# A change to a kernel

A Trainium2 kernel in raw Bass. Each change is traced through the code before it is run; then its result is given, and at the end why.

## The inputs

The reference program's inputs, by name, type and shape:

~~~text
L0_attn_x: float32 [4, 1024, 128]
L0_attn_qkv_w: float32 [384, 128]
L0_attn_temperature: float32 [16, 1, 1]
L0_attn_proj_w: float32 [128, 128]
L0_attn_proj_b: float32 [128]
L0_ffn_weight_q: int8 [128, 128]
L0_ffn_weight_scale: float32 [128]
L0_ffn_bias: float32 [128]
L1_attn_Wq: float32 [128, 128]
L1_attn_Wk: float32 [128, 128]
L1_attn_Wv: float32 [128, 128]
L1_attn_q_gamma: float32 [8]
L1_attn_q_beta: float32 [8]
L1_attn_k_gamma: float32 [8]
L1_attn_k_beta: float32 [8]
L1_attn_Wo: float32 [128, 128]
L1_attn_bo: float32 [128]
L1_ffn_w_gate: int32 [384, 128]
L1_ffn_w_up: int32 [384, 128]
L1_ffn_w_down: int32 [128, 384]
~~~

## The kernel

This version passes the check below. Parts that the changes do not touch are left out, as marked.

~~~python
from contextlib import ExitStack
import numpy as np
import concourse.bass as bass
from concourse import mybir
ALU = mybir.AluOpType
ACT = mybir.ActivationFunctionType
AX = mybir.AxisListType
F32 = mybir.dt.float32
F32R = mybir.dt.float32r
BF16 = mybir.dt.bfloat16
I32 = mybir.dt.int32
I8 = mybir.dt.int8
P = 128
B, S, C = 4, 1024, 128
H, D = 16, 8
GH = 4
GB = H // GH
HR = P // GH
HALF = 512
NH2 = S // HALF
KT = S // P
TC = HALF // P
NCH = B * S // HALF
HID = 384
NJ = HID // P
PARTS = 2
PRODUCTS = PARTS * PARTS
SLOTS = 3
PS = 6
KB = 3
VB = 3
YA = 4
ACC, SIDE = 6, 7
# ... lines 34 to 40 left out
PASSES = [(layer, c // NH2, c % NH2, g) for layer, c in CHUNKS for g in range(GB)]
NP = len(PASSES)
# ... lines 43 to 50 left out
STEPS = []
FIRST, LAST_STEP = [], []
for p_, (layer_, b_, qh_, g_) in enumerate(PASSES):
# ... lines 54 to 58 left out
NS = len(STEPS)
# ... lines 60 to 65 left out
LN_UNITS = [("dve", "ln_stats", 0, 1.3), ("dve", "ln_aggr", 0, 1.2), ("dve", "ln_rs1", 0, 1.0),
            ("dve", "ln_rs2", 0, 1.2), ("dve", "ln_out", 0, 1.0)]
PREP = [("pe", "qkv", t, 0.6) for t in range(TC)] + \
# ... lines 69 to 79 left out
LAST = [("dve", "bias", 0, 0.7), ("pe", "attnT", 0, 0.7), ("pe", "proj", 0, 0.8)] + LN_UNITS + [("pe", "normT", 0, 1.5)] + \
       [("pe", w, j, 0.8) for j in range(NJ) for w in ("gate", "up")] + \
# ... lines 82 to 92 stand in the diff
        at.append(at[-1] + act_time(s) + (0.6 if STEPS[s][6] else 0.0))
    at += [at[-1] + 2.0, at[-1] + 4.0]
    jobs = []
    for c in range(2, NCH):
        after = first_slot(passes_of(0, c // NH2 * NH2 - NH2 - 1)[-1]) + 3 if c >= 2 * NH2 else 0
        jobs.append(dict(name="prep", c=c, after=after, due=first_slot(passes_of(0, c // NH2 * NH2)[0]) - 4))
    for c in range(NCH):
        after = LAST_STEP[passes_of(0, c)[-1]] + 4
        jobs.append(dict(name="mid", c=c, after=after, due=min(first_slot(passes_of(1, c)[0]) - 4, after + 28)))
    for c in range(NCH - 1):
        after = LAST_STEP[passes_of(1, c)[-1]] + 4
        jobs.append(dict(name="last", c=c, after=after, due=min(after + 32, NS)))
    jobs.append(dict(name="consts", c=0, after=3, due=16))
    for j in jobs:
# ... lines 107 to 122 stand in the diff
        done = False
        for p in range(NP):
            if LAST_STEP[p] + 3 == s:
                out[s].append((None, p, "pe", "turn", p))
                dve, lag, done = max(dve, at[s + 1] + 1.0) + 0.7, lag + 0.75, True
        for j in live:
            if done or not started(j):
# ... lines 130 to 135 stand in the diff
            out[s].append((j["name"], j["c"], e, what, k))
            j["n"] += 1
# ... lines 138 to 150 left out
                j["ready"] = dve
    for j in jobs:
# ... lines 153 to 166 stand in the diff
FILL = number_fills()
def slot_of(name, c, what, k):
    for s, items in enumerate(SIDE_ORDER):
# ... lines 170 to 176 stand in the diff
        if p >= GB:
            for c in range(b * NH2, b * NH2 + (NH2 if layer == 0 else qh + 1)):
# ... lines 179 to 184 stand in the diff
check_order()
class Chain:
    def __init__(self, eng, sem):
        self.eng, self.sem, self.n = eng, sem, 0
    def step(self, ins):
        self.n += 1
        ins.then_inc(self.sem, 1)
        return self.n
    def need(self):
        self.eng.wait_ge(self.sem, self.n)
    def link(self, ins):
        self.step(ins)
        self.need()
def bc(ap, shape):
    return ap.to_broadcast(shape)
# ... lines 200 to 203 left out
    ch.link(v.scalar_tensor_tensor(out=t, in0=y, scalar=-0.5, in1=y, op0=ALU.mult, op1=ALU.mult))
    ch.link(v.tensor_tensor(t, t, x, ALU.mult))
    ch.link(v.scalar_tensor_tensor(out=y, in0=t, scalar=1.5, in1=y, op0=ALU.add, op1=ALU.mult))
# ... lines 207 to 210 left out
def program(nc, a, ctx):
    sb = lambda n, s, d: ctx.enter_context(nc.sbuf_tensor(n, s, d))
    sem = lambda n: ctx.enter_context(nc.semaphore(n))
    parts_dram = nc.dram_tensor("parts_scratch", (2, 2, B, GB * P, S), F32, kind="Internal").ap()
    shift_dram = nc.dram_tensor("shift_scratch", (GH * PARTS, HALF), F32, kind="Internal").ap()
    x_all = sb("x_all", [P, NCH, TC, C], F32)
    ya = sb("ya", [P, YA, TC, C], F32)
    v_all = sb("v_all", [P, 2, 2, KT, C], F32)
    w_qkv = sb("w_qkv", [P, 2, 3 * C], F32)
# ... lines 220 to 223 left out
    w_hid = sb("w_hid", [P, 2, HID], F32R)
    w_down = sb("w_down", [P, HID], F32)
    vecs = sb("vecs", [P, 4, C], F32)
    temp = sb("temp", [P, H], F32)
    gb = sb("gb", [P, 2, 2, D], F32)
# ... lines 229 to 231 left out
    ident = sb("ident", [P, P], F32)
    ident_b = sb("ident_b", [P, P], BF16)
    q_st = sb("q_st", [P, KB, HALF], F32R)
    k_st = sb("k_st", [P, KB, S], F32R)
    v_st = sb("v_st", [P, VB, KT, GH, HR], F32)
# ... lines 237 to 241 left out
    future = sb("future", [P, P], F32)
    row_max = sb("row_max", [P, GH, TC], F32)
    shift_parts = sb("shift_parts", [P, 4, GH, PARTS, TC], F32R)
# ... lines 245 to 251 stand in the diff
            "qkv": sb(f"{name}_qkv", [P, TC, 3 * C], F32), "sq": sb(f"{name}_sq", [P, TC, 2 * C], F32),
            "qk": sb(f"{name}_qk", [P, TC, 2 * C], F32), "st": sb(f"{name}_st", [P, 3, TC * 32], F32),
            "part": sb(f"{name}_part", [P, 2, PARTS, HALF], F32R),
        }
    tok = {}
    for name in ("mid", "last"):
        tok[name] = {
            "st": sb(f"{name}_tok", [P, 7, 2 * TC], F32), "bn": sb(f"{name}_bn", [P, TC, 6], F32),
            "y1": sb(f"{name}_y1", [P, TC, C], F32), "y2": sb(f"{name}_y2", [P, TC, C], F32),
            "yT": sb(f"{name}_yT", [P, HALF], F32),
        }
    yTp = sb("yTp", [P, PARTS, HALF], F32R)
    cst = sb("cst", [P, 3, 2 * H], F32)
    yo = sb("yo", [P, TC, C], F32)
    xq = sb("xq", [P, TC, C], BF16)
# ... lines 267 to 279 stand in the diff
    v_in, more_v_in = sem("v_in"), sem("more_v_in")
    scores_ready = sem("scores_ready")
    probs_ready = sem("probs_ready")
    masked = sem("masked")
    sums_ready = sem("sums_ready")
# ... lines 285 to 290 stand in the diff
    qk_ready = named("qk_ready")
    parts_ready = named("parts_ready")
    parts_out = named("parts_out")
    own = {n: sem(f"{n}_own") for n in ("prep", "mid", "last", "turn")}
    xq_ready = sem("xq_ready")
    attn_ready, norm_ready = {n: sem(f"{n}_attn") for n in tok}, {n: sem(f"{n}_norm") for n in tok}
    tanh_ready, out_ready, y_out = sem("tanh_ready"), sem("out_ready"), sem("y_out")
    row_scores, row_read, shift_made = sem("row_scores"), sem("row_read"), sem("shift_made")
    shiftT_ps, shift_copied, shift_own = sem("shiftT_ps"), sem("shift_copied"), sem("shift_own")
# ... lines 300 to 307 stand in the diff
        return b * NH2 + (NH2 if layer == 0 else qh + 1)
    block = ctx.enter_context(nc.Block())
# ... lines 310 to 318 stand in the diff
        def load_rows(p):
            layer, b, qh, g = PASSES[p]
            sp.wait_ge(parts_out[layer_job[layer]], 16 * NOUT * chunks_needed(layer, b, qh))
            if p >= KB:
                sp.wait_ge(scores_ready, 2 * FIRST[p - KB + 1])
# ... lines 324 to 326 left out
        def store_parts(name, c, u):
            sp.wait_ge(parts_ready[name], c * 2 + (2 - u))
            view = parts_dram[layer_job.index(name), u, c // NH2].rearrange("(r y) s -> r y s", y=PRODUCTS)
# ... lines 330 to 355 stand in the diff
                         (w_hid_i[:, 1, :], a["w_up"]),
                         (w_hid_i[:, 2, :].rearrange("p (j c) -> p j c", j=NJ),
                          a["w_down"].rearrange("(j p) c -> p j c", p=P)),
                         (vecs[:, 0, :], a["b_proj"].partition_broadcast(P)),
                         (vecs[:, 1, :], a["s_ffn"].partition_broadcast(P)),
                         (vecs[:, 2, :], a["b_ffn"].partition_broadcast(P)),
# ... lines 362 to 372 stand in the diff
        far_scores = sp.value_load(far_any[0:1, 0:1], min_val=0, max_val=1)
        def shift_rows(p):
            sp.wait_ge(shift_copied, p + 1)
            sp.dma_start(shift_dram.rearrange("r (t q) -> (r t) q", q=P), shiftT[:]).then_inc(shift_out, 16)
            sp.wait_ge(shift_out, p * 16 + 16)
# ... lines 378 to 380 left out
        todo = [(first_slot(p), 0, "shifts", p, None) for p in range(NP)]
# ... lines 382 to 387 left out
        for name in job:
            for c in range(2 if name == "prep" else 0, NCH):
# ... lines 390 to 396 stand in the diff
                if what == "shifts":
                    if shifted:
# ... lines 399 to 411 left out
        sp.wait_ge(y_out, 16 * NCH)
        for name in job:
            sp.wait_ge(parts_out[name], 16 * NOUT * NCH)
    @block.gpsimd
    def _(pool):
        g_ = nc.gpsimd
        g_.memset(ident[:], 0.0).then_inc(pool_consts, 1)
# ... lines 419 to 435 stand in the diff
                                  .rearrange("p t (h d) -> p t h d", d=D))
        def load_v(p):
            layer, b, qh, g = PASSES[p]
            if p >= VB:
                pool.wait_ge(sums_ready, FIRST[p - VB + 1])
            pool.wait_ge(v_stored[layer_job[layer]], chunks_needed(layer, b, qh))
            copy_v(p, slice(0, keys_of(layer, qh) // P)).then_inc(v_in, 1)
        def mask(s):
            for pr in range(2):
                k = 2 * s + pr
                pool.wait_ge(probs_ready, k + 1)
                block_ = probs[:, k % PS, :, 0:P]
                g_.affine_select(out=block_, in_=block_, compare_op=ALU.is_ge, fill=0.0, base=0,
# ... lines 449 to 462 stand in the diff
        todo = [(s + 1, 0, "mask", s) for s in range(NS) if STEPS[s][4]]
        for p in range(1, NP):
# ... lines 465 to 470 left out
        todo.sort(key=lambda x: x[:2])
        for _, _, what, n in todo:
# ... lines 473 to 478 left out
    @block.scalar
    def _(act):
# ... lines 481 to 486 stand in the diff
                act.wait_ge(side_filled, FILL[None, p - 2, "turn", p - 2] + 1)
            nc.scalar.activation(oT[:, p % 2, :], acc, ACT.Copy).then_inc(sums_copied, 1)
        for s in range(NS):
            p, kt, lo, w, m, first, last = STEPS[s]
# ... lines 491 to 505 left out
            if STEPS[s - 2][6]:
                copy_sums(STEPS[s - 2][0])
# ... lines 508 to 513 stand in the diff
        def turn4(src, dst, idn):
# ... lines 515 to 521 stand in the diff
            if what == "turn":
                pe.wait_ge(sums_copied, k + 1)
                last_ = turn4(lambda t: oT[:, k % 2, t * P:(t + 1) * P], side, ident)
            elif what == "attnT":
                if name == "mid" and c == 0:
                    pe.wait_ge(late_consts, 1)
# ... lines 528 to 538 stand in the diff
                last_ = turn4(lambda t: xq[:, t, :], side_b, ident_b)
            elif what == "ffn":
# ... lines 541 to 555 stand in the diff
                               start=(n == 0), stop=(n == PARTS - 1))
            elif what == "down":
                for j in range(NJ):
                    last_ = mm(side[:, k * P:(k + 1) * P], hT[:, j, k * P:(k + 1) * P],
                               w_down[:, j * P:(j + 1) * P], start=(j == 0), stop=(j == NJ - 1))
            last_.then_inc(side_filled, 1)
# ... lines 562 to 572 stand in the diff
                h = k % 2 * 2 + e
                row = slice(h * HR, (h + 1) * HR)
                last_ = mm(slot(k)[:, e, 0:w], k_st[row, p % KB, kt * P:(kt + 1) * P],
# ... lines 576 to 580 left out
        def sums(s):
# ... lines 582 to 596 left out
            last_.then_inc(sums_ready, 1)
        def shifts(p):
            layer, b, qh, g = PASSES[p]
            k = 2 * FIRST[p]
# ... lines 601 to 607 stand in the diff
                if p * NR + r >= 2:
# ... lines 609 to 611 left out
                for kh in range(-(-keys // HALF)):
                    w = min(HALF, keys - kh * HALF)
                    last_ = mm(ps[:, 2 * (r % 2) + kh, 0:w], q_st[row, p % KB, t * P:(t + 1) * P],
                               k_st[row, p % KB, kh * HALF:kh * HALF + w], start=True, stop=True)
                last_.then_inc(row_scores, 1)
# ... lines 617 to 633 stand in the diff
                for k in (2 * s + 3, 2 * s + 4):
# ... lines 635 to 652 left out
    def _(dve):
        v = nc.vector
        tt, ts, stt = v.tensor_tensor, v.tensor_scalar, v.scalar_tensor_tensor
        chain = {n: Chain(dve, own[n]) for n in own}
# ... lines 657 to 663 stand in the diff
            ch.link(ts(gb[:, :, 0, :], gb[:, :, 0, :], float(D) ** -0.5, None, ALU.mult))
# ... lines 665 to 711 left out
        side_t = side.rearrange("p (t c) -> p t c", t=TC)
        def layernorm(name, what, src, dst):
            ch, s_, bn = chain[name], tok[name]["st"], tok[name]["bn"]
            if what == "ln_stats":
                for t in range(TC):
                    ch.step(v.bn_stats(bn[:, t, :], src[:, t, :]))
                ch.need()
            elif what == "ln_aggr":
                for t in range(TC):
                    ch.step(v.bn_aggr(s_[:, 0, 2 * t:2 * t + 2], bn[:, t, :]))
                ch.need()
                mv = s_[:, 0, :].rearrange("p (t a) -> p t a", a=2)
                ch.link(ts(s_[:, 1, 0:TC], mv[:, :, 1], LN_EPS, None, ALU.add))
            elif what == "ln_rs1":
                rsqrt_begin(v, ch, s_[:, 2, 0:TC], s_[:, 1, 0:TC], s_[:, 3, 0:TC])
                rsqrt_newton(v, ch, s_[:, 2, 0:TC], s_[:, 1, 0:TC], s_[:, 3, 0:TC])
            elif what == "ln_rs2":
                for _ in range(2):
                    rsqrt_newton(v, ch, s_[:, 2, 0:TC], s_[:, 1, 0:TC], s_[:, 3, 0:TC])
            else:
                for t in range(TC):
                    ch.step(ts(dst[:, t, :], src[:, t, :], s_[:, 0, 2 * t:2 * t + 1], s_[:, 2, t:t + 1],
# ... lines 734 to 740 stand in the diff
                by = lambda x: x.rearrange("p t (u c) -> p t u c", c=C)
                per = lambda k: s_[:, k, 0:n].rearrange("p (t u) -> p t u", u=2)
                wide = [P, TC, 2, C]
            else:
                by = lambda x: x.rearrange("p t (h d) -> p t h d", d=D)
                per = lambda k: s_[:, k, 0:n].rearrange("p (t h) -> p t h", t=TC)
                wide = [P, TC, 2 * H, D]
            by_u = lambda x: x.rearrange("p t (u h d) -> p t u h d", u=2, d=D)
            table = lambda k, d: bc(rot[:, k, tiles_of(c), :, d].unsqueeze(3), [P, TC, 2, H, d.stop - d.start])
            if what == "square":
                ch.link(tt(sq[:], qk, qk, ALU.mult))
            elif what == "norms":
                ch.link(v.tensor_reduce(per(0), by(sq[:]), AX.X, ALU.add))
            elif what == "rs1":
                if name == "prep":
                    ch.link(ts(s_[:, 0, 0:n], s_[:, 0, 0:n], 1e-24, None, ALU.max))
                else:
                    ch.link(ts(s_[:, 0, 0:n], s_[:, 0, 0:n], 1.0 / D, LN_EPS, ALU.mult, ALU.add))
                rsqrt_begin(v, ch, s_[:, 1, 0:n], s_[:, 0, 0:n], s_[:, 2, 0:n])
                rsqrt_newton(v, ch, s_[:, 1, 0:n], s_[:, 0, 0:n], s_[:, 2, 0:n])
            elif what == "rs2":
                for _ in range(2):
# ... lines 763 to 768 stand in the diff
                dve.sem_inc(qk_ready[name], 1)
            elif what == "rope0":
                ch.link(tt(by_u(sq[:]), by_u(qk), table(0, slice(0, D)), ALU.mult))
            elif what == "rope1":
                for k in range(2):
                    d = slice(k * (D // 2), (k + 1) * (D // 2))
                    ch.step(tt(by_u(out[:])[:, :, :, :, d], by_u(qk)[:, :, :, :, 1 - k::2], table(1, d), ALU.mult))
                ch.need()
            elif what == "rope2":
# ... lines 778 to 810 stand in the diff
                    ch.link(ts(xs, amax, 1e-6, 1.0 / 127, ALU.max, ALU.mult))
# ... lines 812 to 816 left out
                elif what == "round":
                    ch.link(ts(y2[:], y2[:], -128.0, MAGIC, ALU.max, ALU.add))
                    ch.link(ts(xq[:], y2[:], -MAGIC, None, ALU.add))
                    dve.sem_inc(xq_ready, 1)
                elif what == "ffn_bias":
# ... lines 822 to 828 stand in the diff
            if what == "turn":
# ... lines 830 to 833 left out
                tt(out.rearrange("p t (h d) -> p t h d", d=D), got_[:, :, :, 0:D],
                   bc(rd[:].unsqueeze(3), [P, TC, GH, D]), ALU.mult).then_inc(side_read, 1)
                if g == GB - 1:
# ... lines 837 to 851 stand in the diff
                for t in range(TC):
                    op = stt(out=y2[:, t, :], in0=side_t[:, t, :], scalar=xs[:, t:t + 1], in1=vecs[:, 1, :],
                             op0=ALU.mult, op1=ALU.mult)
                    op.then_inc(side_read, 1) if t == TC - 1 else ch.step(op)
                ch.need()
                got()
# ... lines 858 to 871 stand in the diff
                dve.sem_inc(parts_ready[name], 1)
            elif what == "gate":
                dve.wait_ge(tanh_ready, c * NJ + (k + 1))
                stt(out=th[:], in0=th[:], scalar=1.0, in1=side, op0=ALU.add,
                    op1=ALU.mult).then_inc(side_read, 1)
                got()
            elif what == "up":
# ... lines 879 to 885 stand in the diff
            layer, b, qh, g = PASSES[p]
            ch = shift_chain
            if p == 0:
                dve.wait_ge(pool_consts, POOL_CONSTS + 1)
# ... lines 890 to 901 left out
            tt(shift_parts[:, 0, :, 1, :], m, shift_parts[:, 0, :, 0, :].bitcast(F32),
               ALU.subtract).then_inc(shift_made, 1)
            dve.wait_ge(shiftT_ps, p + 1)
            ch.link(v.tensor_copy(shiftT[:], ps[0:GH * PARTS * TC, 4, 0:P]))
            dve.sem_inc(shift_copied, 1)
        def units(items):
# ... lines 908 to 916 stand in the diff
                units(FIRST_KEYS)
# ... lines 918 to 928 left out
        for n, ch in chain.items():
# ... lines 930 to 968 left out
~~~

## The check

Each version is built for the chip and then run in the instruction-level simulator with its race detector on. The run must end, and the outputs must be finite and agree with the reference within bounds. A version can fail by a data race, a semaphore race, a deadlock, NaN or inf, wrong values, a read of memory that it has not written, or a refusal by the build. The simulator fills memory that was never written with NaN and refuses most reads of bytes that still belong to an earlier tile. The race detector takes semaphore waits and drains, with what follows from them, as order. Queue order serves between TensorE's matmuls and transposes, except in the row-tile case below; on another engine it does not order a compute instruction's write after an earlier compute instruction's read, whatever the distance. It also counts as data races, when nothing orders them, two engines on one PSUM bank and 32-partition quadrant, reads included; two matmuls from different row tiles of one tiling mode into one bank and quadrant; and two Pool instructions in which different Q7 cores both read or both write the same 16 partitions, the cores being counted from each operand's start partition. A wait on an engine's compute instruction covers its earlier compute instructions. Most reads of SBUF or PSUM bytes last written under another tensor's name are refused, padding included.

## Change 1, to the kernel above

~~~diff
--- before.py
+++ after.py
@@ -82,11 +82,19 @@
        [("pe", "down", t, 0.3) for t in range(TC)] + \
        [(e, n + "_y" if n == "ln_out" else n, k, t) for e, n, k, t in LN_UNITS]
 CONSTS = [("dve", "weights", 0, 2.0), ("dve", "centre", 0, 2.0), ("dve", "rot", 0, 2.0), ("dve", "rot", 1, 2.0)]
+LAST_END = LAST[:LAST.index(("pe", "gate", 0, 0.8))] + [("pe", "gates", 0, 0.0)] + \
+           [("pe", "downs", 0, 0.0)] + [(e, n + "_y" if n == "ln_out" else n, k, t) for e, n, k, t in LN_UNITS[1:]]
 UNITS = {"prep": PREP, "mid": MID, "last": LAST, "consts": CONSTS}
+def lane(name, c):
+    return "mid" if (name, c) == ("last", NCH - 2) else name
+def norm_number(name, c):
+    return c + 1 if name == "mid" or c < NCH - 2 else NCH + 1 if c == NCH - 2 else NCH - 1
 def act_time(s):
     return 2 * (0.117 + 2 * STEPS[s][3] * 0.00083)
 def pe_time(s):
     return 0.45 + 1.1 * STEPS[s][3] / HALF
+FIRST_KEYS = [("prep", 1, "pe", "qkT", 1), ("prep", 1, "dve", "scale_q", 0), ("prep", 1, "dve", "temp", 0),
+              ("prep", 1, "pe", "qkT", 0)]
 def side_order():
     at = [0.0]
     for s in range(NS):
@@ -107,16 +115,16 @@
         j.update(n=0, ready=0.0)
     jobs.sort(key=lambda j: (j["due"], j["c"]))
     out = [[] for _ in range(NS + 1)]
-    out[0].append(("prep", 1, "pe", "qkT", 1))
-    out[1].append(("prep", 1, "pe", "qkT", 0))
+    out[0] += FIRST_KEYS[:1]
+    out[1] += FIRST_KEYS[1:]
     turns = [LAST_STEP[p] + 3 for p in range(NP)]
     dve, lag, held = at[3], 0.0, 0
     for s in range(2, NS + 1):
         lag = min(max(0.0, lag + (pe_time(s) if s < NS else 1.0) - (at[s + 1] - at[s])), 1.0)
         running = {}
         for j in jobs:
-            if j["n"] < len(UNITS[j["name"]]) and (j["name"] not in running):
-                running[j["name"]] = j
+            if j["n"] < len(UNITS[j["name"]]) and lane(j["name"], j["c"]) not in running:
+                running[lane(j["name"], j["c"])] = j
         live = sorted(running.values(), key=lambda j: (j["due"], j["c"]))
         unit = lambda j: UNITS[j["name"]][j["n"]]
         started = lambda j: j["after"] <= s or (unit(j)[1] == "bias" and j["after"] - 12 <= s)
@@ -130,6 +138,9 @@
                 continue
             e, what, k, cost = unit(j)
             if e != "pe" or j["ready"] > at[s + 1] + 0.8 or s < held or what == "gate" and s + 1 in turns:
+                continue
+            if lane(j["name"], c := j["c"]) == "mid" and j["name"] == "last" and what in ("normT", "gate") and \
+                    any(x["name"] == "last" and x["c"] < c and "down" in [u[1] for u in UNITS["last"][x["n"]:]] for x in jobs):
                 continue
             if lag > 0.8 and j["due"] - s > sum(2.0 if u[0] == "pe" else 0.7 for u in UNITS[j["name"]][j["n"]:]):
                 continue
@@ -153,14 +164,29 @@
         j["left"] = UNITS[j["name"]][j["n"]:]
     return out, jobs
 SIDE_ORDER, JOBS = side_order()
-FIRST_KEYS = [("prep", 1, "pe", "qkT", 1), ("prep", 1, "pe", "qkT", 0)]
-HEAD_ORDER = [("prep", 0, *u[:3]) for u in PREP] + [("prep", 1, *u[:3]) for u in PREP[:-2]]
-END_ORDER = [(j["name"], j["c"], *u[:3]) for j in sorted(JOBS, key=lambda j: j["c"]) for u in j["left"]]
-END_ORDER += [(None, NP - 1, "pe", "turn", NP - 1)] + [("last", NCH - 1, *u[:3]) for u in LAST]
+LEFT = [(j["name"], j["c"], *u[:3]) for j in sorted(JOBS, key=lambda j: j["c"]) for u in j["left"]]
+END = [(None, NP - 1, "pe", "turn", NP - 1)] + [("last", NCH - 1, *u[:3]) for u in LAST_END]
+assert all(x[:2] == ("last", NCH - 2) for x in LEFT), LEFT
+def merged(a, b):
+    def groups(x):
+        out = [[]]
+        for u in x:
+            if u[2] == "pe" or not out[-1]:
+                out.append([])
+            out[-1].append(u)
+        return [g for g in out if g]
+    out, a, b = [], groups(a), groups(b)
+    while a or b:
+        for x in (a, b):
+            if x:
+                out += x.pop(0)
+    return out
+N_END = [x[3] for x in END].index("gates")
+END_ORDER = merged(LEFT, END[:N_END]) + END[N_END:]
 def number_fills():
     out, n = {}, 0
-    for name, c, e, what, k in HEAD_ORDER + [x for items in SIDE_ORDER for x in items] + END_ORDER:
-        if e == "pe":
+    for name, c, e, what, k in [x for items in SIDE_ORDER for x in items] + END_ORDER:
+        if e == "pe" and what not in ("gates", "downs"):
             out[name, c, what, k] = n
             n += 1
     return out
@@ -170,7 +196,7 @@
         for x in items:
             if (x[0], x[1], x[3], x[4]) == (name, c, what, k):
                 return s
-    return -1 if name == "prep" and c < 2 else NS + 1
+    return -1 if name == "prep" and c < 2 else NS + 1 + [(x[0], x[1], x[3], x[4]) for x in END_ORDER].index((name, c, what, k)) / 1000
 def check_order():
     for p, (layer, b, qh, g) in enumerate(PASSES):
         job = ("prep", "mid")[layer]
@@ -179,6 +205,8 @@
                 assert slot_of(job, c, "qkT", 0) < first_slot(p) - 1, (p, c)
         for c in range((b + 2) * NH2, min((b + 3) * NH2, NCH)):
             assert slot_of(job, c, "qkv", TC - 1) > max(FIRST[p - VB + 1], 0) + 3 if p >= VB else True, (p, c)
+    outs = [slot_of("last", c, "ln_out_y", 0) for c in range(NCH)]
+    assert outs == sorted(outs), outs
     for n, (layer, c) in enumerate(CHUNKS[:-YA]):
         turn = slot_of(None, (n + YA) * GB, "turn", (n + YA) * GB)
         assert slot_of(("mid", "last")[layer], c, "attnT", 0) < turn, (layer, c)
@@ -245,7 +273,9 @@
     shiftT = sb("shiftT", [GH * PARTS * TC, P], F32)
     shift_st = sb("shift_st", [P, HALF], F32R)
     ones_st = sb("ones_st", [P, P], F32R)
-    xT = sb("xT", [P, HALF], F32)
+    xT = sb("xT", [P, 2, HALF], F32)
+    warm = sb("warm", [P, HALF], BF16)
+    squares = sb("squares", [P, C], F32)
     job = {}
     for name in ("prep", "mid"):
         job[name] = {
@@ -267,13 +297,14 @@
     xqT = sb("xqT", [P, HALF], BF16)
     hT = sb("hT", [P, NJ, HALF], F32)
     th = sb("th", [P, HALF], F32)
+    th_end = sb("th_end", [P, NJ - 1, HALF], F32)
     ps = ctx.enter_context(nc.psum_tensor("ps", [P, 8, HALF], F32))
     acc, side = ps[:, ACC, :], ps[:, SIDE, :]
     side_b = side.bitcast(BF16)[:, 0:HALF]
     def slot(k):
         q = k % SLOTS
         return ps[:, 2 * q:2 * q + 2, :]
-    w_in, late_in = sem("w_in"), sem("late_in")
+    w_in, small_in, late_in = sem("w_in"), sem("small_in"), sem("late_in")
     pool_consts, flags_made, late_consts = sem("pool_consts"), sem("flags_made"), sem("late_consts")
     rows_in = [sem(f"rows_in{n}") for n in range(KB)]
     more_rows_in = sem("more_rows_in")
@@ -285,6 +316,8 @@
     sums_copied = sem("sums_copied")
     side_filled, side_read = sem("side_filled"), sem("side_read")
     x_in = sem("x_in")
+    warm_ready, head_qkv, norms_ready = sem("warm_ready"), sem("head_qkv"), sem("norms_ready")
+    head_turned, end_filled, h_ready, end_down = sem("head_turned"), sem("end_filled"), sem("h_ready"), sem("end_down")
     named = lambda what: {n: sem(f"{n}_{what}") for n in job}
     qkv_copied = named("qkv_copied")
     v_stored = named("v_stored")
@@ -300,8 +333,11 @@
     shift_out, shift_in = sem("shift_out"), sem("shift_in")
     NOUT = 2 * PARTS
     POOL_CONSTS = 10
+    WARM = 10
     NLATE = 12 + NCH
     layer_job = ("prep", "mid")
+    buffers = lambda name, c: job["mid" if (name, c) == ("prep", 1) else name]
+    th_of = lambda j: th[:] if j == 0 else th_end[:, j - 1, :]
     tiles_of = lambda c: slice((c % NH2) * TC, (c % NH2 + 1) * TC)
     ya_of = lambda layer, c: ya[:, CHUNKS.index((layer, c)) % YA]
     def chunks_needed(layer, b, qh):
@@ -310,9 +346,9 @@
     @block.sync
     def _(sp):
         def load_x(c):
-            if c > 0:
-                sp.wait_ge(qkv_copied["prep"], c)
-            sp.dma_start(xT[:], a["xT"][:, c * HALF:(c + 1) * HALF]).then_inc(x_in, 16)
+            if c >= 2:
+                sp.wait_ge(qkv_copied["prep"], c - 1)
+            sp.dma_start(xT[:, c % 2, :], a["xT"][:, c * HALF:(c + 1) * HALF]).then_inc(x_in, 16)
         def rows(p, u, dst, cols, done):
             layer, b, qh, g = PASSES[p]
             sp.dma_start(dst.bitcast(F32), parts_dram[layer, u, b, g * P:(g + 1) * P, cols]).then_inc(done, 16)
@@ -330,26 +366,14 @@
             for p in range(PARTS):
                 y = slice(p, PRODUCTS, PARTS) if u else slice(p * PARTS, (p + 1) * PARTS)
                 sp.dma_start(view[:, y, (c % NH2) * HALF:(c % NH2 + 1) * HALF],
-                             bc(job[name]["part"][:, u, p, :].bitcast(F32).unsqueeze(1), [P, PARTS, HALF])
+                             bc(buffers(name, c)["part"][:, u, p, :].bitcast(F32).unsqueeze(1), [P, PARTS, HALF])
                              ).then_inc(parts_out[name], 16)
         def store_out(c):
             sp.wait_ge(out_ready, c + 1)
             sp.dma_start(a["out"][c * HALF:(c + 1) * HALF, :].rearrange("(t p) c -> p t c", p=P), yo[:]).then_inc(y_out, 16)
         sp.dma_start(w_qkv[:, 0, :], a["w0_qkv"]).then_inc(w_in, 16)
         load_x(0)
-        for dst, src in ((temp[:], a["temp"].partition_broadcast(P)),
-                         (gb[:, 0, 0, :], a["q_gamma"].partition_broadcast(P)),
-                         (gb[:, 0, 1, :], a["k_gamma"].partition_broadcast(P)),
-                         (gb[:, 1, 0, :], a["q_beta"].partition_broadcast(P)),
-                         (gb[:, 1, 1, :], a["k_beta"].partition_broadcast(P))):
-            sp.dma_start(dst, src).then_inc(w_in, 16)
         load_x(1)
-        store_parts("prep", 0, 1)
-        store_parts("prep", 0, 0)
-        sp.wait_ge(parts_out["prep"], 16 * NOUT)
-        rows(0, 1, k_st[:, 0, 0:HALF], slice(0, HALF), rows_in[0])
-        rows(0, 0, q_st[:, 0, :], slice(0, HALF), rows_in[0])
-        load_x(2)
         for dst, src in ((w_qkv[:, 1, :], a["w1_qkv"]),
                          (w_out[:, 0, :], a["w0_proj"]), (w_out[:, 1, :], a["w1_out"]),
                          (w_ffn8[:], a["w0_ffn"]), (w_hid_i[:, 0, :], a["w_gate"]),
@@ -362,11 +386,23 @@
                          (vecs[:, 3, :], a["b_out"].partition_broadcast(P)),
                          (rope[:].rearrange("p t a d -> p t (a d)"), a["rope"].rearrange("(t p) a -> p t a", p=P))):
             sp.dma_start(dst, src).then_inc(late_in, 16)
+        load_x(2)
+        sp.wait_ge(parts_ready["prep"], 1)
+        for y in range(PRODUCTS):
+            sp.dma_start(k_st[y:P:PRODUCTS, 0, 0:HALF].bitcast(F32),
+                         job["prep"]["part"][0:P // PRODUCTS, 1, y % PARTS, :].bitcast(F32)).then_inc(rows_in[0], 16)
+        store_parts("prep", 0, 1)
+        store_parts("prep", 0, 0)
+        sp.wait_ge(parts_ready["prep"], 3)
+        for y in range(PRODUCTS):
+            sp.dma_start(k_st[y:P:PRODUCTS, 0, HALF:S].bitcast(F32),
+                         job["mid"]["part"][0:P // PRODUCTS, 1, y % PARTS, :].bitcast(F32)).then_inc(more_rows_in, 16)
         store_parts("prep", 1, 1)
-        sp.wait_ge(parts_out["prep"], 16 * (NOUT + PARTS))
-        rows(0, 1, k_st[:, 0, HALF:S], slice(HALF, S), more_rows_in)
+        for c in range(2):
+            sp.dma_start(x_all[:, c, :, :], a["x"][c * HALF:(c + 1) * HALF, :]
+                         .rearrange("(t p) c -> p t c", p=P)).then_inc(late_in, 16)
         store_parts("prep", 1, 0)
-        for c in range(NCH):
+        for c in range(2, NCH):
             sp.dma_start(x_all[:, c, :, :], a["x"][c * HALF:(c + 1) * HALF, :]
                          .rearrange("(t p) c -> p t c", p=P)).then_inc(late_in, 16)
         sp.wait_ge(flags_made, 1)
@@ -390,7 +426,7 @@
                 for u in (1, 0):
                     todo.append((slot_of(name, c, "qkT", u) + 1, 1, name, c, u))
         for c in range(NCH):
-            todo.append((slot_of("last", c, "ln_out_y", 0) + 1, 4, "out", c, None))
+            todo.append((slot_of("last", c, "ln_out_y", 0) + (1 if c < NCH - 2 else 0.0005), 4, "out", c, None))
         todo.sort(key=lambda x: x[:2])
         def steps(shifted):
             for _, _, what, n, u in todo:
@@ -419,17 +455,13 @@
         pool.wait_ge(pool_consts, 1)
         g_.affine_select(out=ident[:], in_=ident[:], compare_op=ALU.not_equal, fill=1.0, base=0,
                          pattern=[[-1, P]], channel_multiplier=1).then_inc(pool_consts, 1)
-        g_.memset(future[:], 0.0).then_inc(pool_consts, 1)
         g_.memset(v_st[:, 0], 0.0).then_inc(pool_consts, 1)
-        pool.wait_ge(pool_consts, 4)
-        g_.affine_select(out=future[:], in_=future[:], compare_op=ALU.is_ge, fill=-1e38, base=0,
-                         pattern=[[-1, P]], channel_multiplier=1).then_inc(pool_consts, 1)
+        pool.wait_ge(pool_consts, 3)
         g_.memset(v_st[:, 0, :, :, D:D + 1], 1.0).then_inc(pool_consts, 1)
-        g_.tensor_copy(ident_b[:], ident[:]).then_inc(pool_consts, 1)
         def store_v(name, c):
             pool.wait_ge(qkv_copied[name], c + 1)
             g_.tensor_copy(v_all[:, layer_job.index(name), c // NH2 % 2, tiles_of(c), :],
-                           job[name]["qkv"][:, :, 2 * C:3 * C]).then_inc(v_stored[name], 1)
+                           buffers(name, c)["qkv"][:, :, 2 * C:3 * C]).then_inc(v_stored[name], 1)
         def copy_v(p, t):
             layer, b, qh, g = PASSES[p]
             return g_.tensor_copy(v_st[:, p % VB, t, :, 0:D], v_all[:, layer, b % 2, t, g * GH * D:(g + 1) * GH * D]
@@ -449,14 +481,18 @@
                                  pattern=[[0, 2], [1, P]], channel_multiplier=-1).then_inc(masked, 1)
         store_v("prep", 0)
         pool.wait_ge(v_stored["prep"], 1)
-        pool.wait_ge(pool_consts, 7)
+        pool.wait_ge(pool_consts, 4)
         copy_v(0, slice(0, TC)).then_inc(v_in, 1)
-        g_.memset(v_st[:, 1:VB], 0.0).then_inc(pool_consts, 1)
-        pool.wait_ge(pool_consts, 8)
-        g_.memset(v_st[:, 1:VB, :, :, D:D + 1], 1.0).then_inc(pool_consts, 1)
         store_v("prep", 1)
         pool.wait_ge(v_stored["prep"], 2)
         copy_v(0, slice(TC, KT)).then_inc(more_v_in, 1)
+        g_.memset(v_st[:, 1:VB], 0.0).then_inc(pool_consts, 1)
+        g_.memset(future[:], 0.0).then_inc(pool_consts, 1)
+        pool.wait_ge(pool_consts, 6)
+        g_.memset(v_st[:, 1:VB, :, :, D:D + 1], 1.0).then_inc(pool_consts, 1)
+        g_.affine_select(out=future[:], in_=future[:], compare_op=ALU.is_ge, fill=-1e38, base=0,
+                         pattern=[[-1, P]], channel_multiplier=1).then_inc(pool_consts, 1)
+        g_.tensor_copy(ident_b[:], ident[:]).then_inc(pool_consts, 1)
         pool.wait_ge(pool_consts, 9)
         g_.memset(shift_parts[:].bitcast(F32), 0.0).then_inc(pool_consts, 1)
         g_.memset(ones_st[:].bitcast(F32), 1.0).then_inc(pool_consts, 1)
@@ -481,6 +517,32 @@
         def tanh(c, j):
             act.wait_ge(side_filled, FILL["last", c, "gate", j] + 1)
             nc.scalar.activation(th[:], side, ACT.Tanh, scale=0.5 / 127).then_inc(tanh_ready, 1)
+        def head():
+            for dst, src in ((temp[:], a["temp"].partition_broadcast(P)),
+                             (gb[:, 0, 0, :], a["q_gamma"].partition_broadcast(P)),
+                             (gb[:, 0, 1, :], a["k_gamma"].partition_broadcast(P)),
+                             (gb[:, 1, 0, :], a["q_beta"].partition_broadcast(P)),
+                             (gb[:, 1, 1, :], a["k_beta"].partition_broadcast(P))):
+                act.dma_start(dst, src).then_inc(small_in, 16)
+            done = 0
+            for c in range(2):
+                j = buffers("prep", c)
+                for t in range(TC):
+                    act.wait_ge(head_qkv, c * TC + t + 1)
+                    bank = ps[:, c * TC + t, 0:3 * C]
+                    for u in range(2):
+                        if done:
+                            act.wait_ge(norms_ready, done)
+                        nc.scalar.activation(squares[:], bank[:, u * C:(u + 1) * C], ACT.Square,
+                                             accum_out=j["st"][:, 0, 2 * t + u:2 * t + u + 1]).then_inc(norms_ready, 1)
+                        done += 1
+                    copied = nc.scalar.activation(j["qkv"][:, t, :], bank, ACT.Copy)
+                copied.then_inc(qkv_copied["prep"], 1)
+            act.wait_ge(parts_ready["prep"], 2)
+            for y in range(PRODUCTS):
+                act.dma_start(q_st[y:P:PRODUCTS, 0, :].bitcast(F32),
+                              job["prep"]["part"][0:P // PRODUCTS, 0, y // PARTS, :].bitcast(F32)).then_inc(rows_in[0], 16)
+        head()
         def copy_sums(p):
             act.wait_ge(sums_ready, LAST_STEP[p] + 1)
             if p >= 2:
@@ -508,6 +570,9 @@
         for name, c, e, what, j in END_ORDER:
             if what == "gate":
                 tanh(c, j)
+        for j in range(NJ):
+            act.wait_ge(end_filled, 2 * j + 1)
+            nc.scalar.activation(th_of(j), ps[:, 2 * j, :], ACT.Tanh, scale=0.5 / 127).then_inc(tanh_ready, 1)
     @block.tensor
     def _(pe):
         mm, tp = nc.tensor.matmul, nc.tensor.transpose
@@ -515,7 +580,27 @@
             for t in range(TC):
                 last_ = tp(dst[:, t * P:(t + 1) * P], src(t), idn[:])
             return last_
+        def gates():
+            pe.wait_ge(norm_ready["last"], norm_number("last", NCH - 1))
+            pe.wait_ge(probs_ready, 2 * NS)
+            for j in range(NJ):
+                for u in range(2):
+                    for n in range(PARTS):
+                        last_ = mm(ps[:, 2 * j + u, :], w_hid[:, u, j * P:(j + 1) * P], yTp[:, n, :],
+                                   start=(n == 0), stop=(n == PARTS - 1))
+                    last_.then_inc(end_filled, 1)
+        def downs():
+            pe.wait_ge(h_ready, NJ)
+            for t in range(TC):
+                for j in range(NJ):
+                    last_ = mm(ps[:, t, 0:P], hT[:, j, t * P:(t + 1) * P], w_down[:, j * P:(j + 1) * P],
+                               start=(j == 0), stop=(j == NJ - 1))
+                last_.then_inc(end_down, 1)
         def stage(name, c, what, k):
+            if what == "gates":
+                return gates()
+            if what == "downs":
+                return downs()
             fill = FILL[name, c, what, k]
             if fill:
                 pe.wait_ge(side_read, fill)
@@ -528,11 +613,11 @@
                 pe.wait_ge(attn_ready[name], c + 1)
                 last_ = turn4(lambda t: ya_of(0 if name == "mid" else 1, c)[:, t, :], side, ident)
             elif what == "normT":
-                pe.wait_ge(norm_ready[name], c + 1)
-                last_ = turn4(lambda t: x_all[:, c, t, :] if name == "mid" else tok[name]["y1"][:, t, :], side, ident)
+                pe.wait_ge(norm_ready[lane(name, c)], norm_number(name, c))
+                last_ = turn4(lambda t: x_all[:, c, t, :] if name == "mid" else tok[lane(name, c)]["y1"][:, t, :], side, ident)
             elif what == "proj":
                 for t in range(TC):
-                    last_ = mm(side[:, t * P:(t + 1) * P], tok[name]["yT"][:, t * P:(t + 1) * P],
+                    last_ = mm(side[:, t * P:(t + 1) * P], tok[lane(name, c)]["yT"][:, t * P:(t + 1) * P],
                                w_out[:, 0 if name == "mid" else 1, :], start=True, stop=True)
             elif what == "xqT":
                 pe.wait_ge(xq_ready, c + 1)
@@ -541,15 +626,14 @@
                 for t in range(TC):
                     last_ = mm(side[:, t * P:(t + 1) * P], xqT[:, t * P:(t + 1) * P], w_ffn[:], start=True, stop=True)
             elif what == "qkv":
-                src = xT if name == "prep" else tok[name]["yT"]
+                src = xT[:, c % 2] if name == "prep" else tok[name]["yT"]
                 if name == "prep" and k == 0:
                     pe.wait_ge(x_in, c * 16 + 16)
                 last_ = mm(side[:, 0:3 * C], src[:, k * P:(k + 1) * P], w_qkv[:, 0 if name == "prep" else 1, :],
                            start=True, stop=True)
             elif what == "qkT":
-                if k == 1:
-                    pe.wait_ge(qk_ready[name], c + 1)
-                last_ = turn4(lambda t: job[name]["qk"][:, t, k * C:(k + 1) * C], side, ident)
+                pe.wait_ge(qk_ready[name], 2 * c + 2 - k)
+                last_ = turn4(lambda t: buffers(name, c)["qk"][:, t, k * C:(k + 1) * C], side, ident)
             elif what in ("gate", "up"):
                 for n in range(PARTS):
                     last_ = mm(side, w_hid[:, 0 if what == "gate" else 1, k * P:(k + 1) * P], yTp[:, n, :],
@@ -562,11 +646,11 @@
         def scores(k, shifted):
             p, kt, lo, w, m, first, last = STEPS[k // 2]
             if k % 2 == 0 and first:
-                pe.wait_ge(rows_in[p % KB], 32 * (p // KB + 1))
+                pe.wait_ge(rows_in[p % KB], 32 * (p // KB + 1) + (32 * PRODUCTS - 32 if p % KB == 0 else 0))
                 if shifted:
                     shifts(p)
             if k % 2 == 0 and p == 0 and kt == TC:
-                pe.wait_ge(more_rows_in, 16)
+                pe.wait_ge(more_rows_in, 16 * PRODUCTS)
             if k >= SLOTS:
                 pe.wait_ge(probs_ready, k - SLOTS + 1)
             for e in range(2):
@@ -601,7 +685,7 @@
             if k:
                 pe.wait_ge(probs_ready, k)
             if p == 0:
-                pe.wait_ge(more_rows_in, 16)
+                pe.wait_ge(more_rows_in, 16 * PRODUCTS)
                 pe.wait_ge(pool_consts, POOL_CONSTS + 1)
             for r in range(NR):
                 h, t = divmod(r, TC)
@@ -617,17 +701,29 @@
             pe.wait_ge(shift_made, p + 1)
             tp(ps[:, 4, 0:P], shift_parts[:].bitcast(F32).rearrange("p z h a t -> p (z h a t)"), ident[:]).then_inc(shiftT_ps, 1)
             pe.wait_ge(shift_in, 64 * (p + 1))
+        pe.wait_ge(warm_ready, 1)
+        for n in range(WARM):
+            mm(ps[:, SIDE, :], warm[:, 0:P], warm[:], start=True, stop=True)
+        pe.wait_ge(w_in, 16)
+        for c in range(2):
+            pe.wait_ge(x_in, 16 * (c + 1))
+            for t in range(TC):
+                mm(ps[:, c * TC + t, 0:3 * C], xT[:, c, t * P:(t + 1) * P], w_qkv[:, 0, :],
+                   start=True, stop=True).then_inc(head_qkv, 1)
         pe.wait_ge(pool_consts, 2)
-        pe.wait_ge(w_in, 16 * 6)
-        for name, c, e, what, k in HEAD_ORDER:
-            if e == "pe":
-                stage(name, c, what, k)
+        pe.wait_ge(qkv_copied["prep"], 1)
+        for u in (1, 0):
+            pe.wait_ge(qk_ready["prep"], 2 - u)
+            turn4(lambda t: job["prep"]["qk"][:, t, u * C:(u + 1) * C], ps[:, u, :], ident).then_inc(head_turned, 1)
+        pe.wait_ge(qkv_copied["prep"], 2)
         pe.wait_ge(flags_made, 1)
         far_scores = pe.value_load(far_any[0:1, 0:1], min_val=0, max_val=1)
         def steps(shifted):
             if shifted:
                 for name, c, e, what, k in FIRST_KEYS:
-                    stage(name, c, what, k)
+                    if e == "pe":
+                        stage(name, c, what, k)
+            pe.wait_ge(parts_ready["prep"], 2)
             for k in range(SLOTS):
                 scores(k, shifted)
             for s in range(NS + 1):
@@ -657,7 +753,8 @@
         cc = Chain(dve, sem("consts_own"))
         shift_chain = Chain(dve, shift_own)
         def first_consts():
-            dve.wait_ge(w_in, 16 * 6)
+            v.memset(warm[:], 0.0).then_inc(warm_ready, 1)
+            dve.wait_ge(small_in, 16 * 5)
             ch = cc
             ch.link(v.reciprocal(temp[:], temp[:]))
             ch.link(ts(tfac[:], bc(temp[:].unsqueeze(2), [P, H, D]), 1.0 / D, None, ALU.mult))
@@ -734,7 +831,7 @@
                                ALU.subtract, ALU.mult))
                 ch.need()
         def rows_norm(name, c, what):
-            j, ch = job[name], chain[name]
+            j, ch = buffers(name, c), chain[name]
             qk, sq, out, s_ = j["qkv"][:, :, 0:2 * C], j["sq"], j["qk"], j["st"]
             n = TC * (2 if name == "prep" else 2 * H)
             if name == "prep":
@@ -763,6 +860,14 @@
                     rsqrt_newton(v, ch, s_[:, 1, 0:n], s_[:, 0, 0:n], s_[:, 2, 0:n])
             elif what == "scale":
                 ch.link(tt(by(out[:] if name == "prep" else qk), by(qk), bc(per(1).unsqueeze(3), wide), ALU.mult))
+                if name == "prep":
+                    dve.sem_inc(qk_ready[name], 1)
+            elif what in ("scale_q", "scale_k"):
+                u = 0 if what == "scale_q" else 1
+                ch.link(tt(out[:, :, u * C:(u + 1) * C], qk[:, :, u * C:(u + 1) * C],
+                           bc(per(1)[:, :, u].unsqueeze(2), [P, TC, C]), ALU.mult))
+                if u:
+                    dve.sem_inc(qk_ready[name], 1)
             elif what == "temp":
                 ch.link(tt(out[:, :, 0:C], out[:, :, 0:C],
                            bc(tfac[:].rearrange("p h d -> p (h d)").unsqueeze(1), [P, TC, C]), ALU.mult))
@@ -778,33 +883,34 @@
                 ch.link(tt(out[:], out[:], sq[:], ALU.add))
             else:
                 ch.link(tt(by_u(out[:]), by_u(out[:]), table(2, slice(0, D)), ALU.add))
-                dve.sem_inc(qk_ready[name], 1)
+                dve.sem_inc(qk_ready[name], 2)
         def piece(name, c, what, k):
             if name == "consts":
                 later_consts(what, k)
-            elif what in ("square", "norms", "rs1", "rs2", "scale", "temp", "rope0", "rope1", "rope2", "rope3"):
+            elif what in ("square", "norms", "rs1", "rs2", "scale", "scale_q", "scale_k", "temp", "rope0", "rope1", "rope2", "rope3"):
                 rows_norm(name, c, what)
             else:
-                ch, y1, y2, s_ = chain[name], tok[name]["y1"], tok[name]["y2"], tok[name]["st"]
+                ln = lane(name, c)
+                ch, y1, y2, s_ = chain[ln], tok[ln]["y1"], tok[ln]["y2"], tok[ln]["st"]
                 if what == "bias":
                     if name == "mid" and c == 0:
                         dve.wait_ge(late_in, 16 * NLATE)
                     ch.link(tt(x_all[:, c, :, :], x_all[:, c, :, :],
                                bc(vecs[:, 0 if name == "mid" else 3, :].unsqueeze(1), [P, TC, C]), ALU.add))
                 elif what == "ln_out":
-                    layernorm(name, what, y2, y1)
+                    layernorm(ln, what, y2, y1)
                     if name == "last":
-                        dve.sem_inc(norm_ready[name], 1)
+                        dve.sem_inc(norm_ready[ln], 1)
                 elif what == "ln_out_x":
-                    layernorm(name, what, y2, x_all[:, c])
-                    dve.sem_inc(norm_ready[name], 1)
+                    layernorm(ln, what, y2, x_all[:, c])
+                    dve.sem_inc(norm_ready[ln], 1)
                 elif what == "ln_out_y":
                     if c:
                         dve.wait_ge(y_out, c * 16)
-                    layernorm(name, what, y2, yo)
+                    layernorm(ln, what, y2, yo)
                     dve.sem_inc(out_ready, 1)
                 elif what in ("ln_stats", "ln_aggr", "ln_rs1", "ln_rs2"):
-                    layernorm(name, what, y2, None)
+                    layernorm(ln, what, y2, None)
                 elif what == "amax":
                     amax, xs, rs = s_[:, 4, 0:TC], s_[:, 5, 0:TC], s_[:, 6, 0:TC]
                     ch.link(v.tensor_reduce(amax, y1[:], AX.X, ALU.max, apply_absolute_value=True))
@@ -822,7 +928,25 @@
                     ch.link(tt(y1[:], y1[:], bc(vecs[:, 2, :].unsqueeze(1), [P, TC, C]), ALU.add))
                 elif what == "add":
                     ch.link(tt(y2[:], y2[:], y1[:], ALU.add))
+        def end_gates():
+            for j in range(NJ):
+                dve.wait_ge(tanh_ready, NJ * (NCH - 1) + j + 1)
+                chain["last"].link(stt(out=th_of(j), in0=th_of(j), scalar=1.0, in1=ps[:, 2 * j, :], op0=ALU.add, op1=ALU.mult))
+                dve.wait_ge(end_filled, 2 * j + 2)
+                stt(out=hT[:, j, :], in0=ps[:, 2 * j + 1, :], scalar=0.5 / 127 ** 3, in1=th_of(j), op0=ALU.mult,
+                    op1=ALU.mult).then_inc(h_ready, 1)
+        def end_downs():
+            ch, b = chain["last"], tok["last"]
+            for t in range(TC):
+                dve.wait_ge(end_down, t + 1)
+                ch.link(tt(b["y2"][:, t, :], ps[:, t, 0:P], b["y1"][:, t, :], ALU.add))
+                ch.step(v.bn_stats(b["bn"][:, t, :], b["y2"][:, t, :]))
+            ch.need()
         def read(name, c, what, k):
+            if what == "gates":
+                return end_gates()
+            if what == "downs":
+                return end_downs()
             fill = FILL[name, c, what, k]
             got = lambda: dve.wait_ge(side_read, fill + 1)
             dve.wait_ge(side_filled, fill + 1)
@@ -837,15 +961,15 @@
                     got()
                     dve.sem_inc(attn_ready[("mid", "last")[layer]], 1)
             elif what == "normT" and name == "last":
-                ch = chain[name]
+                ch = chain[lane(name, c)]
                 ch.link(v.tensor_copy(yTp[:, 0, :], side))
                 tt(yTp[:, 1, :], side, yTp[:, 0, :].bitcast(F32), ALU.subtract).then_inc(side_read, 1)
             elif what in ("attnT", "normT"):
-                v.tensor_copy(tok[name]["yT"][:], side).then_inc(side_read, 1)
+                v.tensor_copy(tok[lane(name, c)]["yT"][:], side).then_inc(side_read, 1)
             elif what == "xqT":
                 v.tensor_copy(xqT[:], side_b).then_inc(side_read, 1)
             elif what == "proj":
-                tt(tok[name]["y2"][:], side_t, x_all[:, c, :, :], ALU.add).then_inc(side_read, 1)
+                tt(tok[lane(name, c)]["y2"][:], side_t, x_all[:, c, :, :], ALU.add).then_inc(side_read, 1)
                 got()
             elif what == "ffn":
                 ch, y2, xs = chain[name], tok[name]["y2"], tok[name]["st"][:, 5, 0:TC]
@@ -858,14 +982,21 @@
             elif what == "qkv":
                 if k == 0 and c:
                     dve.wait_ge(v_stored[name], c)
+                if k == 0 and (name, c) == ("mid", 0):
+                    dve.wait_ge(v_stored["prep"], 2)
                 v.tensor_copy(job[name]["qkv"][:, k, :], side[:, 0:3 * C]).then_inc(side_read, 1)
                 if k == TC - 1:
                     got()
                     dve.sem_inc(qkv_copied[name], 1)
             elif what == "qkT":
-                part, ch = job[name]["part"], chain[name]
-                if k == 1 and c:
+                part, ch = buffers(name, c)["part"], chain[name]
+                if k == 1 and c and (name, c) != ("prep", 1):
                     dve.wait_ge(parts_out[name], c * (16 * NOUT))
+                if k == 1 and (name, c) == ("mid", 0):
+                    dve.wait_ge(parts_out["prep"], 2 * (16 * NOUT))
+                    dve.wait_ge(more_rows_in, 16 * PRODUCTS)
+                if k == 1 and (name, c) == ("prep", 2):
+                    dve.wait_ge(rows_in[0], 32 * PRODUCTS)
                 ch.link(v.tensor_copy(part[:, k, 0, :], side))
                 tt(part[:, k, 1, :], side, part[:, k, 0, :].bitcast(F32), ALU.subtract).then_inc(side_read, 1)
                 got()
@@ -879,7 +1010,8 @@
                 stt(out=hT[:, k, :], in0=side, scalar=0.5 / 127 ** 3, in1=th[:], op0=ALU.mult,
                     op1=ALU.mult).then_inc(side_read, 1)
             elif what == "down":
-                tt(tok[name]["y2"][:, k, :], side_t[:, k, :], tok[name]["y1"][:, k, :], ALU.add).then_inc(side_read, 1)
+                b = tok[lane(name, c)]
+                tt(b["y2"][:, k, :], side_t[:, k, :], b["y1"][:, k, :], ALU.add).then_inc(side_read, 1)
                 if k == TC - 1:
                     got()
         def shifts(p):
@@ -908,9 +1040,22 @@
             for name, c, e, what, k in items:
                 read(name, c, what, k) if e == "pe" else piece(name, c, what, k)
         first_consts()
-        units(HEAD_ORDER[:len(PREP)])
         flags()
-        units(HEAD_ORDER[len(PREP):])
+        for c in range(2):
+            dve.wait_ge(norms_ready, 2 * TC * (c + 1))
+            for what in ("rs1", "rs2"):
+                rows_norm("prep", c, what)
+            dve.wait_ge(qkv_copied["prep"], c + 1)
+            rows_norm("prep", c, "scale_k")
+            if c == 0:
+                rows_norm("prep", c, "scale_q")
+                rows_norm("prep", c, "temp")
+                for u in (1, 0):
+                    dve.wait_ge(head_turned, 2 - u)
+                    part = job["prep"]["part"]
+                    chain["prep"].link(v.tensor_copy(part[:, u, 0, :], ps[:, u, :]))
+                    chain["prep"].link(tt(part[:, u, 1, :], ps[:, u, :], part[:, u, 0, :].bitcast(F32), ALU.subtract))
+                    dve.sem_inc(parts_ready["prep"], 1)
         far_scores = dve.value_load(far_any[0:1, 0:1], min_val=0, max_val=1)
         def steps(shifted):
             if shifted:
~~~

### Trace

1. Hunks in order.
 - Schedule: `LAST_END`, `lane`, `norm_number`, a longer `FIRST_KEYS`, `merged`, `END_ORDER`; `number_fills` drops the head and skips `gates`/`downs`.
 - Buffers: `xT` becomes [P, 2, HALF]; `warm`, `squares`, `th_end` are new. Semaphores: `small_in`, `warm_ready`, `head_qkv`, `norms_ready`, `head_turned`, `end_filled`, `h_ready`, `end_down`.
 - SP: `load_x` is double-buffered; the first rows go SBUF to SBUF; late loads move up; `x_all` loads are split.
 - Pool: constants reordered, `store_v` through `buffers`.
 - ACT: `head()`, three end tanhs. PE: warm matmuls, head qkv into banks 0..7, head turns into banks 1 and 0, `gates`, `downs`.
 - DVE: split scales, end units, new head, waits for buffer reuse.

2. Head PSUM. `warm` matmuls write bank 7, and c=1, t=3 writes bank 7 again, both on PE with full rows. Does ACT collide with PE? ACT waits `head_qkv` c*4+t+1 for its own bank, so PE has moved on to another one. The head turns write banks 1 and 0 after `qkv_copied["prep"]` reaches 1, which ends ACT's reads of banks 0..3. DVE reads them behind `head_turned`. Scores start after `pe.wait_ge(parts_ready["prep"], 2)`, which follows DVE's linked reads.

3. Head statistics. ACT writes columns 2t+u of `st[:, 0]`, eight per chunk; DVE waits `norms_ready` at 8, then 16. `squares` is rewritten only behind `act.wait_ge(norms_ready, done)`. `qkv` is read after `qkv_copied` 1 or 2. `warm` is written by `v.memset` before `warm_ready`.

4. `qk_ready["prep"]`: chunk 0 gives 1 at `scale_k` and 2 at `temp`; chunk 1 gives 3 in the head and 4 in `FIRST_KEYS`; later chunks give one at `scale` and one at `temp`. PE waits `2 * c + 2 - k`: 3 for c=1, k=1 and 4 for k=0. Mid adds 2 at once. The counts agree.

5. Direct rows. Four SP DMAs add 64 and four ACT DMAs add 64 to `rows_in[0]`: 128. PE waits 32 + 96 = 128 for p=0 and 64 + 96 = 160 for p=3. `more_rows_in` gets 4*16 = 64 = `16 * PRODUCTS`. Destination row 4r+y takes source row r, and part y%2 (keys) or y//2 (queries), matching the views in `store_parts`.

6. Reuse of the mid buffers by prep 1. Mid 0 waits `v_stored["prep"]` 2 before writing `qkv`, and `parts_out["prep"]` 128 plus `more_rows_in` 64 before writing `part`. Prep 2 waits `rows_in[0]` 128 and `parts_out["prep"]` 128. All readers of the old bytes are covered.

7. Pool constants. Up to the first `copy_v` there are 4; then v_st 5, future 6, ones 7, future select 8, `ident_b` 9. The waits 3, 4, 6 and 9 fit, and two more give 11 = `POOL_CONSTS + 1`.

8. `x_in`. Before, `load_x(1)` held `sp.wait_ge(qkv_copied["prep"], 1)`, so load 0 had been consumed before load 1 started. Now the wait is under `if c >= 2`. SP runs `load_x(0)` and `load_x(1)` back to back, both with `.then_inc(x_in, 16)`. Does PE's first wait name one of them? PE does `pe.wait_ge(x_in, 16 * (c + 1))`: 16 at c=0, 32 at c=1. With two DMAs in flight the value 16 can be any mixture: all of load 1, or 8 from each.

9. Could queue order on SP close that? The Trainium skill's page on DMA says completion is not FIFO per issuing engine, and that two DMAs in flight on one semaphore can let a wait pass before the earlier one has landed; it asks for one semaphore per in-flight slot. Between the two issues stands no wait. `pe.wait_ge(w_in, 16)` concerns `w_qkv[:, 0, :]` only. The 16 can therefore be met while `xT[:, 0]` is partly unwritten. The wait at 32 is sound.

10. The same shape follows in steady state: `load_x(2)` waits `qkv_copied` 1 and `load_x(3)` waits 2, neither implying that load 2 has landed, while `stage` waits 48 for c=2. The slot times of these loads are left out, so only the 16 case is certain. Elsewhere the kernel keeps concurrent streams apart: `rows_in[n]` per slot, `more_rows_in`, and `small_in` split from `w_in`. The `late_in` and `parts_out` waits take totals.

11. End counts. `norm_ready["last"]` receives chunks 0..NCH-3 and NCH-1, so NCH-1 is right. `gates` uses banks 0..5 after `probs_ready` 2*NS; `downs` writes 0..3 after `h_ready` 3, past DVE's reads. `h_ready` is on DVE's last read of each pair.

12. `gates` reads `yTp`, which DVE writes in `read` of `normT` with `.then_inc(side_read, 1)`. What orders the read? `gates` returns before `pe.wait_ge(side_read, fill)`, and its `norm_ready` value is reached in `ln_out`, ahead of `normT`. A PE unit of `LEFT` placed after `normT` by `merged` would wait for `side_read` past it. `END[:N_END]` has four groups (turn, attnT, proj, normT); how many `LEFT` has depends on scheduler lines left out. With four or fewer this is a data race on `yTp`; it comes at the kernel's end.

13. Weighing: the shared `x_in` holds on every schedule and is met at PE's first head matmul; the `yTp` question depends on unseen lines and comes last. The forecast is a semaphore race on `x_in` at 16, with a data race as the next likeliest report.

Verdict before the run: it fails with a semaphore race (chance of passing: 12 in 100).

### Result

The version failed with a semaphore race.

~~~text
SemaphoreRace: PE (I-4590) waits for semaphore $119 x_in >= 16, which can be met by SP (I-53) (incremented it to 16) and also by SP (I-54) (incremented it to 32): on hardware the wait may pass after either.
~~~

## Trying a fix

Steps 8 to 10 found it. SP I-53 and I-54 are `load_x(0)` and `load_x(1)`, unseparated on $119 `x_in`; PE I-4590 is the c=0 wait for 16. Each half of `xT` needs its own count, at the head wait and the wait in `stage` alike.

~~~diff
--- before.py
+++ after.py
@@ -316,5 +316,5 @@
     sums_copied = sem("sums_copied")
     side_filled, side_read = sem("side_filled"), sem("side_read")
-    x_in = sem("x_in")
+    x_in = [sem(f"x_in{n}") for n in range(2)]
     warm_ready, head_qkv, norms_ready = sem("warm_ready"), sem("head_qkv"), sem("norms_ready")
     head_turned, end_filled, h_ready, end_down = sem("head_turned"), sem("end_filled"), sem("h_ready"), sem("end_down")
@@ -349,5 +349,5 @@
             if c >= 2:
                 sp.wait_ge(qkv_copied["prep"], c - 1)
-            sp.dma_start(xT[:, c % 2, :], a["xT"][:, c * HALF:(c + 1) * HALF]).then_inc(x_in, 16)
+            sp.dma_start(xT[:, c % 2, :], a["xT"][:, c * HALF:(c + 1) * HALF]).then_inc(x_in[c % 2], 16)
         def rows(p, u, dst, cols, done):
             layer, b, qh, g = PASSES[p]
@@ -629,5 +629,5 @@
                 src = xT[:, c % 2] if name == "prep" else tok[name]["yT"]
                 if name == "prep" and k == 0:
-                    pe.wait_ge(x_in, c * 16 + 16)
+                    pe.wait_ge(x_in[c % 2], c // 2 * 16 + 16)
                 last_ = mm(side[:, 0:3 * C], src[:, k * P:(k + 1) * P], w_qkv[:, 0 if name == "prep" else 1, :],
                            start=True, stop=True)
@@ -707,5 +707,5 @@
         pe.wait_ge(w_in, 16)
         for c in range(2):
-            pe.wait_ge(x_in, 16 * (c + 1))
+            pe.wait_ge(x_in[c], 16)
             for t in range(TC):
                 mm(ps[:, c * TC + t, 0:3 * C], xT[:, c, t * P:(t + 1) * P], w_qkv[:, 0, :],
~~~

`load_x(c)` for c >= 2 waits until chunk c - 2 was copied, which follows PE's wait for that chunk's load, so each half has at most one load in flight. Its counts are 16, 32 and so on, and `c // 2 * 16 + 16` names them. One more semaphore is used. The main remaining risk is the unordered read of `yTp` in `gates` from step 12, which rests on the unprinted scheduler lines, besides anything else that the early stop hid. Chance of passing: 57 in 100.

The patched version passed the check.

The pass confirms that one count per half of `xT` closes the race; the patched version was not run on a chip. It cures the fault and keeps both loads in flight together, giving up one more semaphore. The head wait and the one in `stage` changed together, so neither is proven alone. The doubt over `yTp`, which rested on unprinted scheduler lines, did not show as a race, so the read that the try calls unordered was ordered in this run.

## Why change 1 failed

The deciding rule: a wait for a count proves that the DMAs it counts have landed only if each increment it did not count is ordered after the wait, or after the increments that it counted. The message applies it, and the Trainium skill's page on DMA agrees: each in-flight slot needs its own semaphore. Before the change, `if c > 0:` with `sp.wait_ge(qkv_copied["prep"], c)` kept one load in flight.

The race can give wrong values on a chip: that page reports stale data measured on trn2 from this pattern, and the matmul could read `xT[:, 0]` before it had landed.

The trace in hindsight. The forecast was right. Steps 8 and 9 decided it: the moved guard, then the wait at 16.

Step 9 is false in "The wait at 32 is sound". `load_x(2)` waits only for `qkv_copied` 1, which chunk 0 alone gives, so loads 0 and 2 can make 32 while load 1 is still in flight (not run). Step 10's "only the 16 case is certain" falls with it, since those lines are printed.

Step 12's doubt over `yTp` rested on left-out scheduler lines. The patched version keeps `gates()` and `merged` unchanged and passes the race detector, which closes it for the simulator.

To carry over. When a single buffer becomes two slots and the guard on its loads is loosened, check whether two DMAs can now be in flight on one semaphore, and test every wait value on it against each subset of those loads.
